# Decay-matrix construction in `dec_unit`, and the log-gate preparation in `norm` that feeds it

A Trainium2 kernel in Tile, reviewed for correctness before it was run.

## The reference

~~~python
import numpy as np
import jax
import jax.numpy as jnp
def _softmax(x, axis=-1):
    return jax.nn.softmax(x, axis=axis)
def _gelu(x):
    return jax.nn.gelu(x, approximate=True)
def _silu(x):
    return jax.nn.silu(x)
def _sigmoid(x):
    return jax.nn.sigmoid(x)
def _layernorm(x, axis=-1, eps=1e-05):
    m = jnp.mean(x, axis=axis, keepdims=True)
    v = jnp.var(x, axis=axis, keepdims=True)
    return (x - m) / jnp.sqrt(v + eps)
def _scatter_add(tgt, idx, src, axis=0):
    return tgt.at[idx].add(src)
def _segment_sum(src, seg, n):
    return jax.ops.segment_sum(src, seg, n)
kernel_name = 'mk_prb_d1_jaxref_r4_efdf30'
def setup_inputs(seed: int=0):
    np.random.seed(seed)
    _w = jnp.asarray
    def _L0_attn_setup():
        import jax, jax.numpy as jnp
        import numpy as np
        H = 16
        DK = 128
        DV = 128
        HID = 512
        KS = 4
        def _causal_dwconv(x, w, b):
            xc = jnp.transpose(x, (0, 2, 1))
            out = jax.lax.conv_general_dilated(xc, w[:, None, :], window_strides=(1,), padding=[(KS - 1, 0)], feature_group_count=xc.shape[1], dimension_numbers=('NCH', 'OIH', 'NCH'))
            out = out + b[None, :, None]
            return jnp.transpose(out, (0, 2, 1))
        def _forward(x, Wq, Wk, Wv, Wa, ba, Wb, bb, Wg, Wo, qcw, qcb, kcw, kcb, vcw, vcb, ln_w, ln_b):
            B, T, _ = x.shape
            q = jax.nn.silu(_causal_dwconv(x @ Wq, qcw, qcb))
            k = jax.nn.silu(_causal_dwconv(x @ Wk, kcw, kcb))
            v = jax.nn.silu(_causal_dwconv(x @ Wv, vcw, vcb))
            q = q.reshape(B, T, H, DK)
            k = k.reshape(B, T, H, DK) * DK ** (-0.5)
            v = v.reshape(B, T, H, DV)
            alpha = jax.nn.sigmoid(x @ Wa + ba)
            beta = jax.nn.sigmoid(x @ Wb + bb)
            qT = jnp.transpose(q, (1, 0, 2, 3))
            kT = jnp.transpose(k, (1, 0, 2, 3))
            vT = jnp.transpose(v, (1, 0, 2, 3))
            aT = jnp.transpose(alpha, (1, 0, 2))
            bT = jnp.transpose(beta, (1, 0, 2))
            def step(S, inps):
                qt, kt, vt, at, bt = inps
                Sk = jnp.einsum('bhvk,bhk->bhv', S, kt)
                err = Sk - vt
                S = at[..., None, None] * S - bt[..., None, None] * (err[..., None] * kt[:, :, None, :])
                ot = jnp.einsum('bhvk,bhk->bhv', S, qt)
                return (S, ot)
            S0 = jnp.zeros((B, H, DV, DK), x.dtype)
            _, oT = jax.lax.scan(step, S0, (qT, kT, vT, aT, bT))
            o = jnp.transpose(oT, (1, 0, 2, 3))
            mu = jnp.mean(o, axis=-1, keepdims=True)
            var = jnp.mean(jnp.square(o - mu), axis=-1, keepdims=True)
            o = (o - mu) * jax.lax.rsqrt(var + 1e-05) * ln_w + ln_b
            g = jax.nn.sigmoid(x @ Wg).reshape(B, T, H, DV)
            o = (o * g).reshape(B, T, H * DV)
            return o @ Wo
        key = jax.random.key(seed)
        ks = jax.random.split(key, 16)
        s = 0.02
        inp = {'x': jax.random.normal(ks[0], (4, 512, HID), jnp.float32), 'Wq': jax.random.normal(ks[1], (HID, H * DK), jnp.float32) * s, 'Wk': jax.random.normal(ks[2], (HID, H * DK), jnp.float32) * s, 'Wv': jax.random.normal(ks[3], (HID, H * DV), jnp.float32) * s, 'Wa': jax.random.normal(ks[4], (HID, H), jnp.float32) * s, 'ba': jnp.zeros((H,), jnp.float32), 'Wb': jax.random.normal(ks[5], (HID, H), jnp.float32) * s, 'bb': jnp.zeros((H,), jnp.float32), 'Wg': jax.random.normal(ks[6], (HID, H * DV), jnp.float32) * s, 'Wo': jax.random.normal(ks[7], (H * DV, HID), jnp.float32) * s, 'qcw': jax.random.normal(ks[8], (H * DK, KS), jnp.float32) * 0.3, 'qcb': jnp.zeros((H * DK,), jnp.float32), 'kcw': jax.random.normal(ks[9], (H * DK, KS), jnp.float32) * 0.3, 'kcb': jnp.zeros((H * DK,), jnp.float32), 'vcw': jax.random.normal(ks[10], (H * DV, KS), jnp.float32) * 0.3, 'vcb': jnp.zeros((H * DV,), jnp.float32), 'ln_w': jnp.ones((DV,), jnp.float32), 'ln_b': jnp.zeros((DV,), jnp.float32)}
        return inp
    _L0_attn_in = _L0_attn_setup()
    def _L0_ffn_setup():
        import jax, jax.numpy as jnp
        import numpy as np
        E, H, I, TOPK = (16, 512, 352, 4)
        B, S = (2, 256)
        key = jax.random.key(seed)
        ks = jax.random.split(key, 6)
        hidden_states = jax.random.normal(ks[0], (B, S, H), dtype=jnp.float32)
        topk_idx = jax.random.randint(ks[1], (B, S, TOPK), 0, E)
        topk_weight = jax.random.uniform(ks[2], (B, S, TOPK), dtype=jnp.float32) / TOPK
        gate_weight = jax.random.normal(ks[3], (E, I, H), dtype=jnp.float32) * (1.0 / np.sqrt(H))
        up_weight = jax.random.normal(ks[4], (E, I, H), dtype=jnp.float32) * (1.0 / np.sqrt(H))
        down_weight = jax.random.normal(ks[5], (E, H, I), dtype=jnp.float32) * (1.0 / np.sqrt(I))
        return {'hidden_states': hidden_states, 'topk_idx': topk_idx, 'topk_weight': topk_weight, 'gate_weight': gate_weight, 'up_weight': up_weight, 'down_weight': down_weight}
    _L0_ffn_in = _L0_ffn_setup()
    _d = {'L0_attn_x': _L0_attn_in['x'], 'L0_attn_Wq': _L0_attn_in['Wq'], 'L0_attn_Wk': _L0_attn_in['Wk'], 'L0_attn_Wv': _L0_attn_in['Wv'], 'L0_attn_Wa': _L0_attn_in['Wa'], 'L0_attn_ba': _L0_attn_in['ba'], 'L0_attn_Wb': _L0_attn_in['Wb'], 'L0_attn_bb': _L0_attn_in['bb'], 'L0_attn_Wg': _L0_attn_in['Wg'], 'L0_attn_Wo': _L0_attn_in['Wo'], 'L0_attn_qcw': _L0_attn_in['qcw'], 'L0_attn_qcb': _L0_attn_in['qcb'], 'L0_attn_kcw': _L0_attn_in['kcw'], 'L0_attn_kcb': _L0_attn_in['kcb'], 'L0_attn_vcw': _L0_attn_in['vcw'], 'L0_attn_vcb': _L0_attn_in['vcb'], 'L0_attn_ln_w': _L0_attn_in['ln_w'], 'L0_attn_ln_b': _L0_attn_in['ln_b'], 'L0_ffn_topk_idx': _L0_ffn_in['topk_idx'], 'L0_ffn_topk_weight': _L0_ffn_in['topk_weight'], 'L0_ffn_gate_weight': _L0_ffn_in['gate_weight'], 'L0_ffn_up_weight': _L0_ffn_in['up_weight'], 'L0_ffn_down_weight': _L0_ffn_in['down_weight']}
    _x0 = _d['L0_attn_x']
    _d['L0_attn_x'] = jax.random.normal(jax.random.fold_in(jax.random.key(seed), 1), (2, 2048, 512), dtype=_x0.dtype)
    del _x0
    return _d
def reference(L0_attn_x, L0_attn_Wq, L0_attn_Wk, L0_attn_Wv, L0_attn_Wa, L0_attn_ba, L0_attn_Wb, L0_attn_bb, L0_attn_Wg, L0_attn_Wo, L0_attn_qcw, L0_attn_qcb, L0_attn_kcw, L0_attn_kcb, L0_attn_vcw, L0_attn_vcb, L0_attn_ln_w, L0_attn_ln_b, L0_ffn_topk_idx, L0_ffn_topk_weight, L0_ffn_gate_weight, L0_ffn_up_weight, L0_ffn_down_weight):
    def _L0_attn_ref(x, Wq, Wk, Wv, Wa, ba, Wb, bb, Wg, Wo, qcw, qcb, kcw, kcb, vcw, vcb, ln_w, ln_b):
        import jax, jax.numpy as jnp
        import numpy as np
        H = 16
        DK = 128
        DV = 128
        HID = 512
        KS = 4
        def _causal_dwconv(x, w, b):
            xc = jnp.transpose(x, (0, 2, 1))
            out = jax.lax.conv_general_dilated(xc, w[:, None, :], window_strides=(1,), padding=[(KS - 1, 0)], feature_group_count=xc.shape[1], dimension_numbers=('NCH', 'OIH', 'NCH'))
            out = out + b[None, :, None]
            return jnp.transpose(out, (0, 2, 1))
        def _forward(x, Wq, Wk, Wv, Wa, ba, Wb, bb, Wg, Wo, qcw, qcb, kcw, kcb, vcw, vcb, ln_w, ln_b):
            B, T, _ = x.shape
            q = jax.nn.silu(_causal_dwconv(x @ Wq, qcw, qcb))
            k = jax.nn.silu(_causal_dwconv(x @ Wk, kcw, kcb))
            v = jax.nn.silu(_causal_dwconv(x @ Wv, vcw, vcb))
            q = q.reshape(B, T, H, DK)
            k = k.reshape(B, T, H, DK) * DK ** (-0.5)
            v = v.reshape(B, T, H, DV)
            alpha = jax.nn.sigmoid(x @ Wa + ba)
            beta = jax.nn.sigmoid(x @ Wb + bb)
            qT = jnp.transpose(q, (1, 0, 2, 3))
            kT = jnp.transpose(k, (1, 0, 2, 3))
            vT = jnp.transpose(v, (1, 0, 2, 3))
            aT = jnp.transpose(alpha, (1, 0, 2))
            bT = jnp.transpose(beta, (1, 0, 2))
            def step(S, inps):
                qt, kt, vt, at, bt = inps
                Sk = jnp.einsum('bhvk,bhk->bhv', S, kt)
                err = Sk - vt
                S = at[..., None, None] * S - bt[..., None, None] * (err[..., None] * kt[:, :, None, :])
                ot = jnp.einsum('bhvk,bhk->bhv', S, qt)
                return (S, ot)
            S0 = jnp.zeros((B, H, DV, DK), x.dtype)
            _, oT = jax.lax.scan(step, S0, (qT, kT, vT, aT, bT))
            o = jnp.transpose(oT, (1, 0, 2, 3))
            mu = jnp.mean(o, axis=-1, keepdims=True)
            var = jnp.mean(jnp.square(o - mu), axis=-1, keepdims=True)
            o = (o - mu) * jax.lax.rsqrt(var + 1e-05) * ln_w + ln_b
            g = jax.nn.sigmoid(x @ Wg).reshape(B, T, H, DV)
            o = (o * g).reshape(B, T, H * DV)
            return o @ Wo
        return _forward(x, Wq, Wk, Wv, Wa, ba, Wb, bb, Wg, Wo, qcw, qcb, kcw, kcb, vcw, vcb, ln_w, ln_b)
    def _L0_ffn_ref(hidden_states, topk_idx, topk_weight, gate_weight, up_weight, down_weight):
        import jax, jax.numpy as jnp
        import numpy as np
        E, H, I, TOPK = (16, 512, 352, 4)
        B, S = (2, 256)
        b, s, h = hidden_states.shape
        n_tokens = b * s
        topk = topk_idx.shape[-1]
        x = hidden_states.reshape(n_tokens, h)
        flat_expert = topk_idx.reshape(-1)
        flat_weight = topk_weight.reshape(-1).astype(hidden_states.dtype)
        perm = jnp.argsort(flat_expert)
        tok = jnp.repeat(jnp.arange(n_tokens), topk)[perm]
        xs = x[tok]
        group_sizes = jnp.bincount(flat_expert, length=E).astype(jnp.int32)
        gate = jax.lax.ragged_dot(xs, jnp.swapaxes(gate_weight, 1, 2), group_sizes)
        up = jax.lax.ragged_dot(xs, jnp.swapaxes(up_weight, 1, 2), group_sizes)
        h_act = jax.nn.silu(gate) * up
        down = jax.lax.ragged_dot(h_act, jnp.swapaxes(down_weight, 1, 2), group_sizes)
        w_sorted = flat_weight[perm]
        out = jnp.zeros((n_tokens, h), hidden_states.dtype).at[tok].add(down * w_sorted[:, None])
        return out.reshape(b, s, h)
    x = L0_attn_x
    xn = _layernorm(x, axis=-1)
    x = x + _L0_attn_ref(xn, L0_attn_Wq, L0_attn_Wk, L0_attn_Wv, L0_attn_Wa, L0_attn_ba, L0_attn_Wb, L0_attn_bb, L0_attn_Wg, L0_attn_Wo, L0_attn_qcw, L0_attn_qcb, L0_attn_kcw, L0_attn_kcb, L0_attn_vcw, L0_attn_vcb, L0_attn_ln_w, L0_attn_ln_b) + _L0_ffn_ref(xn, L0_ffn_topk_idx, L0_ffn_topk_weight, L0_ffn_gate_weight, L0_ffn_up_weight, L0_ffn_down_weight)
    return x
_drawn_inputs = setup_inputs
def setup_inputs(seed=0):
    import zlib
    import numpy as np
    out = dict(_drawn_inputs(seed))
    spreads = {'L0_attn_ba': (0.0, 0.8),
     'L0_attn_bb': (0.0, 0.765),
     'L0_attn_qcb': (0.0, 0.1),
     'L0_attn_kcb': (0.0, 0.1),
     'L0_attn_vcb': (0.0, 0.1),
     'L0_attn_ln_w': (1.0, 0.2),
     'L0_attn_ln_b': (0.0, 0.1)}
    factors = {}
    for name, (base, spread) in spreads.items():
        noise = np.random.default_rng([zlib.crc32(name.encode()), seed]).standard_normal(out[name].shape)
        drawn = base * np.exp(spread * noise) if base else spread * noise
        out[name] = jnp.asarray(drawn.astype(out[name].dtype))
    for name, factor in factors.items():
        out[name] = (out[name] * factor).astype(out[name].dtype)
    return out
~~~

## The kernel before

This version passed the check below.

~~~python
from contextlib import ExitStack
import concourse.bass as bass
import concourse.tile as tile
from concourse import mybir
from concourse._compat import with_exitstack
F32 = mybir.dt.float32
I32 = mybir.dt.int32
AF = mybir.ActivationFunctionType
ALU = mybir.AluOpType
PSUM = bass.MemoryType.PSUM
DRAM = bass.MemoryType.DRAM
P = 128
NB, T, HID = 2, 2048, 512
H, D, KS = 16, 128, 4
C = 128
NC = T // C
BLK = 512
NBK = T // BLK
CB = BLK // C
NKT = HID // P
HG = 2
NP = H // HG
NHC = HG * NC
Q = 32
NQ = C // Q
NE, FI, TOPK, NFT = 16, 352, 4, 512
FT = [(0, 128), (128, 128), (256, 96)]
EPS = 1e-5
DW = C + 1
LEVELS = [32, 64]
K_ID, K_LE, K_LT, K_GT, K_ONE = range(5)
K_LVL = {n: 5 + i for i, n in enumerate(LEVELS)}
N_CONST = 5 + len(LEVELS)
@with_exitstack
def block_kernel(ctx, tc, x, wq, wk, wv, wg, wo, wa, wb, ba, bb, par, consts,
                 topk_idx, topk_w, gwT, uwT, dwT, out):
    nc = tc.nc
    cp = ctx.enter_context(tc.tile_pool(name="const", bufs=1))
    dp = ctx.enter_context(tc.tile_pool(name="spill", bufs=1, space=DRAM))
    ps_p = ctx.enter_context(tc.tile_pool(name="ps_p", bufs=2, space=PSUM))
    ps_l = ctx.enter_context(tc.tile_pool(name="ps_l", bufs=3, space=PSUM))
    ps_c = ctx.enter_context(tc.tile_pool(name="ps_c", bufs=3, space=PSUM))
    def bank(pool, tag):
        return pool.tile([P, 512], F32, tag=tag, name=tag)
    cst = cp.tile([P, N_CONST, P], F32)
    nc.sync.dma_start(out=cst, in_=consts.rearrange("p (n j) -> p n j", j=P))
    ident = cst[:, K_ID, :]
    def over(m, *dims):
        a = cst[:, m, :]
        return bass.AP(a.tensor, a.offset, [a.ap[0], *[(0, d) for d in dims], a.ap[1]])
    prm = cp.tile([P, 3 * H * (KS + 1) + 2], F32)
    nc.sync.dma_start(out=prm, in_=par)
    def tap(p, h, j):
        o = (p * H + h) * KS + j
        return prm[:, o:o + 1]
    def cbias(p, h):
        o = 3 * H * KS + p * H + h
        return prm[:, o:o + 1]
    lnh = cp.tile([P, 2], F32)
    nc.vector.tensor_scalar(lnh, prm[:, 3 * H * (KS + 1):], 0.5, None, ALU.mult)
    mhalf = cp.tile([P, 4], F32)
    nc.vector.memset(mhalf, -0.5)
    gtot = [cp.tile([P, NC, H], F32, tag=f"gtot{b}", name=f"gtot{b}") for b in range(NB)]
    gd0 = [cp.tile([P, NC, H], F32, tag=f"gd0{b}", name=f"gd0{b}") for b in range(NB)]
    gd1 = [cp.tile([P, NC, H], F32, tag=f"gd1{b}", name=f"gd1{b}") for b in range(NB)]
    halo = [[cp.tile([P, KS - 1], F32, tag=f"halo{p}{h}", name=f"halo{p}{h}") for h in range(HG)]
            for p in range(3)]
    xT_d = dp.tile([NBK, P, NKT * BLK], F32, name="xT_d")
    rows_d = [dp.tile([2, H, T], F32, name=f"rows_d{b}") for b in range(NB)]
    dec_d = [[[dp.tile([P, CB * HG * DW], F32, name=f"dec_d{b}_{p}_{k}") for k in range(NBK)]
              for p in range(NP)] for b in range(NB)]
    oT_d = [[dp.tile([P, H, C], F32, name=f"oT_d{b}_{c}") for c in range(NC)] for b in range(NB)]
    moe_d = [dp.tile([P, HID], F32, name=f"moe_d{c}") for c in range(NFT // P)]
    k_d = [[dp.tile([HG, P, BLK], F32, name=f"k_d{u}_{k}") for k in range(NBK)]
           for u in range(NB * NP)]
    aT_d = [dp.tile([P, NHC, C], F32, name=f"aT_d{u}") for u in range(NB * NP)]
    X_d = [dp.tile([2, HG, NQ, NC, Q * Q], F32, name=f"X_d{u}") for u in range(NB * NP)]
    xp = ctx.enter_context(tc.tile_pool(name="xT", bufs=5))
    ap = ctx.enter_context(tc.tile_pool(name="first", bufs=1))
    cvp = ctx.enter_context(tc.tile_pool(name="conv", bufs=3))
    xT = {}
    def conv_silu(ps, p, h0, h, blk, dst):
        raw = cvp.tile([P, KS - 1 + BLK], F32, tag="raw", name="raw")
        if blk == 0:
            nc.gpsimd.memset(raw[:, 0:KS - 1], 0.0)
        else:
            nc.gpsimd.tensor_copy(raw[:, 0:KS - 1], halo[p][h])
        nc.scalar.copy(raw[:, KS - 1:], ps)
        if blk < NBK - 1:
            nc.gpsimd.tensor_copy(halo[p][h], raw[:, BLK:])
        cv = cvp.tile([P, BLK], F32, tag="cv", name="cv")
        nc.scalar.activation(cv, ps, AF.Identity, bias=cbias(p, h0 + h), scale=tap(p, h0 + h, KS - 1))
        for j in range(KS - 2, -1, -1):
            nc.vector.scalar_tensor_tensor(
                cv, raw[:, j:j + BLK], tap(p, h0 + h, j), cv, ALU.mult, ALU.add)
        nc.scalar.activation(dst, cv, AF.Silu)
    def load_w(pool, tag, w, h0, name):
        t = pool.tile([P, NKT, HG * D], F32, tag=tag, name=name, bufs=1)
        nc.sync.dma_start(out=t, in_=w[:, h0 * D:(h0 + HG) * D].rearrange("(k p) f -> p k f", p=P))
        return t
    def proj(w, h, xt):
        ps = bank(ps_p, "p")
        for k in range(NKT):
            nc.tensor.matmul(ps, lhsT=w[:, k, h * D:(h + 1) * D], rhs=xt[:, k, :],
                             start=(k == 0), stop=(k == NKT - 1))
        return ps
    def first(u):
        b, hp = divmod(u, NP)
        h0 = hp * HG
        w = load_w(ap, "wk", wk, h0, f"wk{u}")
        for blk in range(NBK):
            xt = get_xT(b, blk)
            for h in range(HG):
                dec = ap.tile([P, CB, DW], F32, tag="decA", name="decA", bufs=2)
                nc.sync.dma_start(
                    out=dec, in_=dec_d[b][hp][blk][:, h * CB * DW:(h + 1) * CB * DW]
                    .rearrange("p (c j) -> p c j", c=CB))
                ps = proj(w, h, xt)
                kt = ap.tile([P, BLK], F32, tag="kf", name="kf", bufs=2)
                conv_silu(ps, 1, h0, h, blk, kt)
                nc.sync.dma_start(out=k_d[u][blk][h], in_=kt)
                yield
                pk = bank(ps_p, "p")
                for c in range(CB):
                    a = kt[:, c * C:(c + 1) * C]
                    nc.tensor.matmul(pk[:, c * C:(c + 1) * C], lhsT=a, rhs=a, start=True, stop=True)
                aT = ap.tile([P, CB, C], F32, tag="aTf", name="aTf", bufs=2)
                nc.vector.scalar_tensor_tensor(
                    aT, pk.rearrange("p (c j) -> p c j", c=CB), -1.0 / D, dec[:, :, 0:C],
                    ALU.mult, ALU.mult)
                o = h * NC + blk * CB
                nc.sync.dma_start(out=aT_d[u][:, o:o + CB, :], in_=aT)
                yield
        Y = ap.tile([P, Q, Q], F32, tag="Y", name="Y")
        for h in range(HG):
            for g in range(NQ):
                o = (h * NQ + g) * NC
                nc.sync.dma_start(
                    out=Y[o:o + NC], in_=aT_d[u][g * Q:(g + 1) * Q, h * NC:(h + 1) * NC,
                                                 g * Q:(g + 1) * Q].rearrange("j c i -> c j i"))
        yield
        for j in range(1, Q - 1):
            n = Q - 1 - j
            t = ap.tile([P, (Q // 2) * (Q // 2)], F32, tag="t", name="t")
            t = t[:, 0:n * j].rearrange("p (c i) -> p c i", i=n)
            col, row = Y[:, 0:j, j:j + 1], Y[:, j:j + 1, j + 1:]
            nc.gpsimd.tensor_tensor(
                t, bass.AP(col.tensor, col.offset, [col.ap[0], (Q, j), (0, n)]),
                bass.AP(row.tensor, row.offset, [row.ap[0], (0, j), (1, n)]), ALU.mult)
            nc.gpsimd.tensor_tensor(Y[:, 0:j, j + 1:], Y[:, 0:j, j + 1:], t, ALU.add)
            if j % 4 == 0:
                yield
        diag = Y[:, 0, 0:1]
        nc.gpsimd.memset(bass.AP(diag.tensor, diag.offset, [diag.ap[0], (Q + 1, Q)]), 1.0)
        X = ap.tile([P, Q, Q], F32, tag="X", name="X")
        nc.gpsimd.tensor_copy(X, Y.rearrange("p j i -> p i j"))
        for s, t in enumerate((X, Y)):
            nc.sync.dma_start(out=X_d[u][s].rearrange("h g c e -> (h g c) e"),
                              in_=t.rearrange("p i j -> p (i j)"))
        yield
    def get_xT(b, blk):
        if (b, blk) not in xT:
            t = xp.tile([P, NKT, BLK], F32, tag="xT", name=f"xT{b}_{blk}")
            nc.sync.dma_start(out=t, in_=xT_d[blk].rearrange("p (k t) -> p k t", k=NKT))
            xT[b, blk] = t
        return xT[b, blk]
    def dec_unit(pool, b, hp, blk, cin, beta):
        h0 = hp * HG
        row = pool.tile([P, HG, BLK], F32, tag="row", name="row")
        nc.sync.dma_start(
            out=row, in_=rows_d[b][0, h0:h0 + HG, blk * BLK:(blk + 1) * BLK].partition_broadcast(P))
        dec = pool.tile([P, HG * CB, DW], F32, tag="dec", name="dec")
        nc.gpsimd.memset(dec[:, :, 0:1], 0.0)
        for h in range(HG):
            for c in range(CB):
                ci = blk * CB + c
                nc.gpsimd.tensor_scalar(
                    row[:, h, c * C:(c + 1) * C], row[:, h, c * C:(c + 1) * C],
                    cin[:, ci, h0 + h:h0 + h + 1], 0.0, ALU.subtract, ALU.min)
        nc.scalar.activation(dec[:, :, 1:], row.rearrange("p h (c j) -> p (h c) j", c=CB), AF.Exp)
        for h in range(HG):
            for c in range(CB):
                ci, n = blk * CB + c, h * CB + c
                nc.vector.scalar_tensor_tensor(
                    dec[:, n, 1:], dec[:, n, 1:], beta[:, ci, h0 + h:h0 + h + 1], cst[:, K_LE, :],
                    ALU.mult, ALU.mult)
        nc.sync.dma_start(out=dec_d[b][hp][blk], in_=dec.rearrange("p c j -> p (c j)"))
    with ExitStack() as es:
        pre = es.enter_context(tc.tile_pool(name="pre", bufs=1))
        wab = pre.tile([P, NKT, 2 * H], F32, tag="wab", name="wab")
        nc.sync.dma_start(out=wab[:, :, 0:H], in_=wa.rearrange("(k p) h -> p k h", p=P))
        nc.sync.dma_start(out=wab[:, :, H:], in_=wb.rearrange("(k p) h -> p k h", p=P))
        bab = pre.tile([P, 2 * H], F32, tag="bab", name="bab")
        nc.sync.dma_start(out=bab[:, 0:H], in_=ba.partition_broadcast(P))
        nc.sync.dma_start(out=bab[:, H:], in_=bb.partition_broadcast(P))
        cin = [pre.tile([P, NC, H], F32, tag=f"cin{b}", name=f"cin{b}") for b in range(NB)]
        beta = [pre.tile([P, NC, H], F32, tag=f"beta{b}", name=f"beta{b}") for b in range(NB)]
        acc = pre.tile([P, NFT // P, HID], F32, tag="acc", name="acc")
        np_ = es.enter_context(tc.tile_pool(name="norm", bufs=2))
        def norm(b):
            psg = bank(ps_l, "l")
            for g in range(NBK):
                xin = [np_.tile([P, HID], F32, tag="xin", name="xin", bufs=5) for _ in range(CB)]
                for i in range(CB):
                    c = g * CB + i
                    nc.sync.dma_start(out=xin[i], in_=x[b, c * C:(c + 1) * C, :])
                mv = np_.tile([P, CB, 2], F32, tag="mv", name="mv")
                for i in range(CB):
                    st = np_.tile([P, 6], F32, tag="st", name="st")
                    nc.vector.bn_stats(st, xin[i])
                    nc.vector.bn_aggr(mv[:, i, :], st)
                ve = np_.tile([P, CB], F32, tag="ve", name="ve")
                nc.vector.tensor_scalar(ve, mv[:, :, 1], EPS, None, ALU.add)
                rs = np_.tile([P, CB], F32, tag="rs", name="rs")
                nc.gpsimd.tensor_tensor(rs, ve, mhalf[:, 0:CB], ALU.pow)
                if b == 0:
                    xt = xT[b, g] = xp.tile([P, NKT, BLK], F32, tag="xT", name=f"xT{b}_{g}")
                else:
                    xt = np_.tile([P, NKT, BLK], F32, tag="xt", name="xt", bufs=1)
                for i in range(CB):
                    c, ts = g * CB + i, slice(i * C, (i + 1) * C)
                    xn = np_.tile([P, HID], F32, tag="xn", name="xn")
                    nc.vector.tensor_scalar(
                        xn, xin[i], mv[:, i, 0:1], rs[:, i:i + 1], ALU.subtract, ALU.mult)
                    pt = bank(ps_c, "c")
                    for k in range(NKT):
                        nc.tensor.transpose(pt[:, k * P:(k + 1) * P], xn[:, k * P:(k + 1) * P], ident)
                    nc.scalar.copy(xt[:, :, ts], pt.rearrange("p (k t) -> p k t", k=NKT))
                    for k in range(NKT):
                        nc.tensor.matmul(
                            psg[:, c * 2 * H:(c + 1) * 2 * H], lhsT=xt[:, k, ts],
                            rhs=wab[:, k, :], start=(k == 0), stop=(k == NKT - 1))
                    yield
                if b > 0:
                    nc.sync.dma_start(out=xT_d[g].rearrange("p (k t) -> p k t", k=NKT), in_=xt)
            z = np_.tile([P, NC, 2 * H], F32, tag="z", name="z", bufs=1)
            nc.vector.tensor_tensor(
                z, psg.rearrange("p (c h) -> p c h", c=NC),
                bass.AP(bab.tensor, bab.offset, [bab.ap[0], (0, NC), bab.ap[1]]), ALU.add)
            az = np_.tile([P, NC, 2 * H], F32, tag="az", name="az", bufs=1)
            nc.vector.scalar_tensor_tensor(az, z, -1.0, z, ALU.mult, ALU.max)
            ez = np_.tile([P, NC, 2 * H], F32, tag="ez", name="ez", bufs=1)
            nc.scalar.activation(ez, az, AF.Exp, scale=-1.0)
            lg = np_.tile([P, NC, H], F32, tag="lg", name="lg", bufs=1)
            nc.scalar.activation(lg, ez[:, :, 0:H], AF.Ln, bias=1.0)
            la = np_.tile([P, NC, H], F32, tag="la", name="la")
            nc.vector.scalar_tensor_tensor(la, z[:, :, 0:H], 0.0, lg, ALU.min, ALU.subtract)
            den = np_.tile([P, NC, H], F32, tag="den", name="den")
            nc.vector.tensor_scalar(den, ez[:, :, H:], 1.0, None, ALU.add)
            nc.vector.reciprocal(den, den)
            nc.vector.scalar_tensor_tensor(beta[b], z[:, :, H:], 0.0, ez[:, :, H:], ALU.is_ge, ALU.max)
            nc.vector.tensor_tensor(beta[b], beta[b], den, ALU.mult)
            yield
            laf = la.rearrange("p c h -> p (c h)")
            two = np_.tile([P, 2, H, NC], F32, tag="two", name="two", bufs=1)
            for name, m in (("in", K_LE), ("ex", K_LT), ("sf", K_GT), ("to", K_ONE)):
                pc = bank(ps_c, "c")
                nc.tensor.matmul(pc[:, 0:NC * H], lhsT=cst[:, m, :], rhs=laf, start=True, stop=True)
                s = pc[:, 0:NC * H].rearrange("p (c h) -> p c h", c=NC)
                if name == "in":
                    nc.vector.tensor_copy(cin[b], s)
                    nc.vector.tensor_copy(two[:, 0].rearrange("p h c -> p c h"), s)
                    nc.scalar.activation(two[:, 1].rearrange("p h c -> p c h"), s, AF.Exp)
                elif name == "to":
                    nc.scalar.activation(gtot[b], s, AF.Exp)
                elif name == "ex":
                    nc.scalar.activation(gd0[b], s, AF.Exp)
                    nc.vector.tensor_scalar(gd0[b], gd0[b], -(D ** -0.5), None, ALU.mult)
                else:
                    sf = np_.tile([P, NC, H], F32, tag="sf", name="sf")
                    nc.scalar.activation(sf, s, AF.Exp)
                    nc.vector.scalar_tensor_tensor(
                        gd1[b], sf, D ** -0.5, beta[b], ALU.mult, ALU.mult)
            twof = two.rearrange("p s h c -> p (s h c)")
            for s in range(2):
                pt = bank(ps_c, "c")
                rt = np_.tile([P, 2, C], F32, tag="rt", name="rt")
                for i in range(2):
                    o = (2 * s + i) * P
                    nc.tensor.transpose(pt[:, i * C:(i + 1) * C], twof[:, o:o + P], ident)
                nc.scalar.copy(rt, pt[:, 0:2 * C].rearrange("p (i t) -> p i t", i=2))
                for i in range(2):
                    nc.sync.dma_start(
                        out=rows_d[b][s, 8 * i:8 * (i + 1), :].rearrange("h (c t) -> (h c) t", c=NC),
                        in_=rt[:, i, :])
            yield
        def drain(*gens):
            for g in gens:
                for _ in g:
                    pass
        drain(norm(0))
        ex = experts(tc, nc, bank, ps_p, ps_l, xT[0, 0], acc, moe_d, topk_idx, topk_w, gwT, uwT, dwT)
        def others():
            for blk in range(NBK):
                dec_unit(np_, 0, 0, blk, cin[0], beta[0])
                yield
            n1 = norm(1)
            for _ in n1:
                yield
            for b in range(NB):
                for hp in range(NP):
                    for blk in range(NBK):
                        if (b, hp) != (0, 0):
                            dec_unit(np_, b, hp, blk, cin[b], beta[b])
                            yield
        ot = others()
        f0 = first(0)
        for i, _ in enumerate(ex):
            for _ in range(2):
                next(ot, None)
            if i > 4:
                next(f0, None)
        drain(ot, f0)
    def bcast(a, n):
        return bass.AP(a.tensor, a.offset, [*a.ap, (0, n)])
    def v3(t):
        return t.rearrange("p (h j) -> p h j", h=HG)
    HW = HG * D
    def recurrence(b):
        with ExitStack() as es:
            bp = es.enter_context(tc.tile_pool(name=f"blk{b}", bufs=2, reuse_waits="tile"))
            k2 = es.enter_context(tc.tile_pool(name=f"chunk{b}", bufs=2, reuse_waits="tile"))
            iDs = [k2.tile([P, 2 * HG, C], F32, tag=f"iD{i}", name=f"iD{b}_{i}", bufs=1) for i in range(3)]
            for t in iDs:
                nc.gpsimd.memset(t, 0.0)
            blocks = [(b * NP + hp, blk) for hp in range(NP) for blk in range(NBK)]
            WS = (("wq", wq), ("wv", wv), ("wg", wg))
            ws, have, found, state = {}, {}, {}, {}
            def projection(n):
                u, blk = blocks[n]
                h0 = (u % NP) * HG
                if u not in ws:
                    ws[u] = [load_w(bp, tag, w, h0, f"{tag}{u}") for tag, w in WS]
                w = ws[u]
                decs, vs, gs = [], [], []
                for h in range(HG):
                    dec = bp.tile([P, CB, DW], F32, tag="decB", name="decB", bufs=4)
                    nc.sync.dma_start(
                        out=dec, in_=dec_d[b][u % NP][blk][:, h * CB * DW:(h + 1) * CB * DW]
                        .rearrange("p (c j) -> p c j", c=CB))
                    decs.append(dec)
                gin = bp.tile([P, HG, BLK], F32, tag="gin", name="gin", bufs=1)
                nc.sync.dma_start(
                    out=gin,
                    in_=rows_d[b][1, h0:h0 + HG, blk * BLK:(blk + 1) * BLK].partition_broadcast(P))
                kt = bp.tile([P, HG, BLK], F32, tag="k", name="k")
                nc.sync.dma_start(out=kt, in_=k_d[u][blk].rearrange("h p t -> p h t"))
                aT = bp.tile([P, HG, CB, C], F32, tag="aT", name="aT")
                nc.sync.dma_start(
                    out=aT, in_=aT_d[u].rearrange("p (h c) j -> p h c j", h=HG)
                    [:, :, blk * CB:(blk + 1) * CB, :])
                qt = bp.tile([P, HG, BLK], F32, tag="q", name="q")
                qg = bp.tile([P, HG, BLK], F32, tag="qg", name="qg")
                for h in range(HG):
                    ps = proj(w[0], h, xT[b, blk])
                    conv_silu(ps, 0, h0, h, blk, qt[:, h, :])
                    yield
                    ps = proj(w[1], h, xT[b, blk])
                    v = bp.tile([P, BLK], F32, tag="v", name="v", bufs=4)
                    conv_silu(ps, 2, h0, h, blk, v)
                    vs.append(v)
                    yield
                nc.gpsimd.tensor_tensor(qg, qt, gin, ALU.mult)
                for h in range(HG):
                    ps = proj(w[2], h, xT[b, blk])
                    g = bp.tile([P, BLK], F32, tag="g", name="g", bufs=4)
                    nc.scalar.activation(g, ps, AF.Tanh, scale=0.5)
                    gs.append(g)
                    yield
                if blk == NBK - 1 and n + 1 < len(blocks):
                    h2 = (u + 1) % NP * HG
                    ws[u + 1] = [load_w(bp, tag, w, h2, f"{tag}{u + 1}") for tag, w in WS]
                have[n] = (decs, kt, aT, qt, qg, vs, gs)
            def before(n, c):
                u, blk = blocks[n]
                hs = slice((u % NP) * HG, (u % NP) * HG + HG)
                decs, kt, aT, qt, _, vs, _ = have[n]
                ci, cs = blk * CB + c, slice(c * C, (c + 1) * C)
                iD = iDs[(n * CB + c) % len(iDs)]
                for g in range(NQ):
                    nc.sync.dma_start(
                        out=iD[g * Q:(g + 1) * Q, :, g * Q:(g + 1) * Q],
                        in_=X_d[u][:, :, g, ci, :].rearrange("s h (i j) -> i (s h) j", j=Q))
                iD = iD.rearrange("p (s h) j -> p s h j", s=2)
                pk = bank(ps_l, "l")
                for h in range(HG):
                    nc.tensor.matmul(pk[:, h * C:(h + 1) * C], lhsT=kt[:, h, cs], rhs=qt[:, h, cs],
                                     start=True, stop=True)
                pT = k2.tile([P, HG, C], F32, tag="pT", name="pT", bufs=3)
                for h in range(HG):
                    nc.vector.scalar_tensor_tensor(
                        pT[:, h, :], pk[:, h * C:(h + 1) * C], D ** -0.5, decs[h][:, c, 1:],
                        ALU.mult, ALU.mult)
                yield
                pkv = bank(ps_l, "l")
                for h in range(HG):
                    nc.tensor.transpose(pkv[:, h * D:(h + 1) * D], kt[:, h, cs], ident)
                    nc.tensor.transpose(pkv[:, HW + h * D:HW + (h + 1) * D], vs[h][:, cs], ident)
                kv = k2.tile([P, 2, HG, D], F32, tag="kv", name="kv")
                nc.scalar.copy(kv.rearrange("p s h j -> p (s h j)"), pkv)
                kg = k2.tile([P, HG, D], F32, tag="kg", name="kg", bufs=3)
                nc.gpsimd.tensor_tensor(kg, kv[:, 0], bcast(gd1[b][:, ci, hs], D), ALU.mult)
                yield
                for n_ in LEVELS:
                    last = n_ == LEVELS[-1]
                    px = bank(ps_l, "l")
                    for h in range(HG):
                        nc.tensor.matmul(px[:, h * C:(h + 1) * C], lhsT=aT[:, h, c, :],
                                         rhs=iD[:, 0, h, :], start=True, stop=True)
                    xs = k2.tile([P, HG, C], F32, tag="xs", name="xs")
                    nc.vector.tensor_tensor(xs, v3(px[:, 0:HW]), over(K_LVL[n_], HG), ALU.mult)
                    yield
                    pz = bank(ps_l, "l")
                    for h in range(HG):
                        if not last:
                            nc.tensor.matmul(pz[:, h * C:(h + 1) * C], lhsT=iD[:, 1, h, :],
                                             rhs=xs[:, h, :], start=True, stop=True)
                        nc.tensor.matmul(pz[:, HW + h * C:HW + (h + 1) * C], lhsT=xs[:, h, :],
                                         rhs=iD[:, 1, h, :], start=True, stop=True)
                    if last:
                        inv = k2.tile([P, HG, C], F32, tag="inv", name="inv", bufs=3)
                        nc.vector.tensor_tensor(inv, v3(pz[:, HW:]), iD[:, 1], ALU.add)
                    else:
                        i2 = k2.tile([P, 2, HG, C], F32, tag="i2", name="i2")
                        nc.vector.tensor_tensor(
                            i2.rearrange("p s h j -> p (s h) j"), pz.rearrange("p (s j) -> p s j", j=C),
                            iD.rearrange("p s h j -> p (s h) j"), ALU.add)
                        iD = i2
                    yield
                found[n, c] = (pT, kv, kg, inv)
            def after(n, c):
                u, blk = blocks[n]
                h0 = (u % NP) * HG
                _, kt, _, _, qg, _, gs = have[n]
                pT, kv, kg, inv = found.pop((n, c))
                ci, cs = blk * CB + c, slice(c * C, (c + 1) * C)
                S = state.get(u)
                if S is None:
                    r = kv[:, 1]
                else:
                    pq = bank(ps_c, "c")
                    for h in range(HG):
                        nc.tensor.matmul(pq[:, h * D:(h + 1) * D], lhsT=kt[:, h, cs], rhs=S[:, h, :],
                                         start=True, stop=True)
                    r = k2.tile([P, HG, D], F32, tag="r", name="r")
                    for h in range(HG):
                        nc.vector.scalar_tensor_tensor(
                            r[:, h, :], pq[:, h * D:(h + 1) * D], gd0[b][:, ci, h0 + h:h0 + h + 1],
                            kv[:, 1, h, :], ALU.mult, ALU.add)
                yield
                pw = bank(ps_c, "c")
                for h in range(HG):
                    nc.tensor.matmul(pw[:, h * D:(h + 1) * D], lhsT=inv[:, h, :], rhs=r[:, h, :],
                                     start=True, stop=True)
                w = k2.tile([P, HG, D], F32, tag="w", name="w")
                nc.scalar.copy(w, v3(pw[:, 0:HW]))
                yield
                pss = bank(ps_c, "c")
                for h in range(HG):
                    nc.tensor.matmul(pss[:, h * D:(h + 1) * D], lhsT=kg[:, h, :], rhs=w[:, h, :],
                                     start=True, stop=True)
                S2 = k2.tile([P, HG, D], F32, tag="S", name="S")
                if S is None:
                    nc.vector.tensor_copy(S2, v3(pss[:, 0:HW]))
                else:
                    for h in range(HG):
                        nc.vector.scalar_tensor_tensor(
                            S2[:, h, :], S[:, h, :], gtot[b][:, ci, h0 + h:h0 + h + 1],
                            pss[:, h * D:(h + 1) * D], ALU.mult, ALU.add)
                state[u] = S2
                po = bank(ps_c, "c")
                for h in range(HG):
                    nc.tensor.matmul(po[:, h * D:(h + 1) * D], lhsT=pT[:, h, :], rhs=w[:, h, :],
                                     start=True, stop=S is None)
                    if S is not None:
                        nc.tensor.matmul(po[:, h * D:(h + 1) * D], lhsT=qg[:, h, cs], rhs=S[:, h, :],
                                         start=False, stop=True)
                yield
                mv = k2.tile([P, HG, 2], F32, tag="mv", name="mv")
                for h in range(HG):
                    st = k2.tile([P, 6], F32, tag="st", name="st")
                    nc.vector.bn_stats(st, po[:, h * D:(h + 1) * D])
                    nc.vector.bn_aggr(mv[:, h, :], st)
                rs = k2.tile([P, HG], F32, tag="rs", name="rs")
                nc.gpsimd.tensor_scalar(rs, mv[:, :, 1], EPS, None, ALU.add)
                nc.gpsimd.tensor_tensor(rs, rs, mhalf[:, 0:HG], ALU.pow)
                o = k2.tile([P, HG, D], F32, tag="o", name="o")
                for h in range(HG):
                    nc.vector.tensor_scalar(o[:, h, :], po[:, h * D:(h + 1) * D], mv[:, h, 0:1],
                                            rs[:, h:h + 1], ALU.subtract, ALU.mult)
                yield
                pt = bank(ps_c, "c")
                for h in range(HG):
                    nc.tensor.transpose(pt[:, h * C:(h + 1) * C], o[:, h, :], ident)
                oT = k2.tile([P, HG, C], F32, tag="oT", name="oT")
                nc.scalar.activation(oT, v3(pt[:, 0:HW]), AF.Identity, bias=lnh[:, 1:2], scale=lnh[:, 0:1])
                for h in range(HG):
                    nc.vector.scalar_tensor_tensor(
                        oT[:, h, :], gs[h][:, cs], 1.0, oT[:, h, :], ALU.add, ALU.mult)
                nc.sync.dma_start(out=oT_d[b][ci][:, h0:h0 + HG, :], in_=oT)
                yield
            for _ in projection(0):
                pass
            steps = [(n, c) for n in range(len(blocks)) for c in range(CB)]
            nxt, fst = iter(()), iter(())
            for m, at in enumerate([*steps, None]):
                a = before(*at) if at else iter(())
                z = after(*steps[m - 1]) if m else iter(())
                if at:
                    n, c = at
                    u, blk = blocks[n]
                    if c == 0:
                        for _ in nxt:
                            pass
                        nxt = projection(n + 1) if n + 1 < len(blocks) else iter(())
                        if blk == 0:
                            for _ in fst:
                                pass
                            fst = first(u + 1) if u + 1 < NB * NP else iter(())
                for tick in range(6):
                    next(a, None)
                    next(z, None)
                    if tick in (1, 4):
                        next(nxt, None)
                    if tick in (0, 3) and at and (blk, c) != (0, 0):
                        next(fst, None)
                for g in (a, z):
                    for _ in g:
                        pass
            for _ in fst:
                pass
    def final(b):
        with tc.tile_pool(name=f"final{b}", bufs=2, reuse_waits="tile") as fp:
            wos = []
            for h in range(H):
                t = fp.tile([P, HID], F32, tag=f"wo{h}", name=f"wo{b}_{h}", bufs=1)
                nc.sync.dma_start(out=t, in_=wo[h * D:(h + 1) * D, :])
                wos.append(t)
            for c in range(NC):
                oT = fp.tile([P, H, C], F32, tag="oTf", name="oTf", bufs=3)
                nc.sync.dma_start(out=oT, in_=oT_d[b][c])
                xin = fp.tile([P, HID], F32, tag="xf", name="xf")
                nc.sync.dma_start(out=xin, in_=x[b, c * C:(c + 1) * C, :])
                if b == 0 and c < NFT // P:
                    me = fp.tile([P, HID], F32, tag="mf", name="mf")
                    nc.sync.dma_start(out=me, in_=moe_d[c])
                    nc.gpsimd.tensor_tensor(xin, xin, me, ALU.add)
                py = bank(ps_p, "p")
                for h in range(H):
                    nc.tensor.matmul(py, lhsT=oT[:, h, :], rhs=wos[h], start=(h == 0), stop=(h == H - 1))
                nc.vector.tensor_tensor(xin, py, xin, ALU.add)
                nc.sync.dma_start(out=out[b, c * C:(c + 1) * C, :], in_=xin)
    for b in range(NB):
        recurrence(b)
        final(b)
def experts(tc, nc, bank, ps_p, ps_m, xt, acc, moe_d, topk_idx, topk_w, gwT, uwT, dwT):
    nt = NFT // P
    with tc.tile_pool(name="moe", bufs=2) as mp:
        idx = mp.tile([P, nt, TOPK], I32, tag="idx", name="idx", bufs=1)
        nc.sync.dma_start(out=idx, in_=topk_idx.rearrange("(c p) k -> p c k", p=P))
        tw = mp.tile([P, nt, TOPK], F32, tag="tw", name="tw", bufs=1)
        nc.sync.dma_start(out=tw, in_=topk_w.rearrange("(c p) k -> p c k", p=P))
        idf = mp.tile([P, nt, TOPK], F32, tag="idf", name="idf", bufs=1)
        nc.vector.tensor_copy(idf, idx)
        we = mp.tile([P, NE, nt], F32, tag="we", name="we", bufs=1)
        for e in range(NE):
            sel = mp.tile([P, nt, TOPK], F32, tag="sel", name="sel")
            nc.vector.scalar_tensor_tensor(sel, idf, float(e), tw, ALU.is_equal, ALU.mult)
            nc.vector.tensor_reduce(we[:, e, :], sel, mybir.AxisListType.X, ALU.add)
        for e in range(NE):
            gw = mp.tile([P, NKT, FI], F32, tag="gw", name="gw")
            nc.sync.dma_start(out=gw, in_=gwT[e].rearrange("(k p) i -> p k i", p=P))
            uw = mp.tile([P, NKT, FI], F32, tag="uw", name="uw")
            nc.sync.dma_start(out=uw, in_=uwT[e].rearrange("(k p) i -> p k i", p=P))
            dw = mp.tile([P, len(FT), HID], F32, tag="dw", name="dw")
            nc.sync.dma_start(out=dw[:, 0:2, :], in_=dwT[e, 0:256, :].rearrange("(k p) o -> p k o", p=P))
            nc.sync.dma_start(out=dw[0:96, 2, :], in_=dwT[e, 256:352, :])
            act = mp.tile([P, len(FT), NFT], F32, tag="act", name="act")
            for i, (f0, fn) in enumerate(FT):
                pg = bank(ps_p, "p")
                pu = bank(ps_p, "p")
                for w, ps in ((gw, pg), (uw, pu)):
                    for k in range(NKT):
                        nc.tensor.matmul(ps[:fn, :], lhsT=w[:, k, f0:f0 + fn], rhs=xt[:, k, :],
                                         start=(k == 0), stop=(k == NKT - 1))
                sg = mp.tile([P, NFT], F32, tag="sg", name="sg")
                nc.scalar.activation(sg[:fn], pg[:fn, :], AF.Silu)
                nc.vector.tensor_tensor(act[:fn, i, :], sg[:fn], pu[:fn, :], ALU.mult)
                yield
            for c in range(nt):
                pd = bank(ps_m, "l")
                for i, (f0, fn) in enumerate(FT):
                    nc.tensor.matmul(pd, lhsT=act[:fn, i, c * P:(c + 1) * P], rhs=dw[:fn, i, :],
                                     start=(i == 0), stop=(i == len(FT) - 1))
                if e == 0:
                    nc.vector.tensor_scalar(acc[:, c, :], pd, we[:, e, c:c + 1], None, ALU.mult)
                else:
                    nc.vector.scalar_tensor_tensor(
                        acc[:, c, :], pd, we[:, e, c:c + 1], acc[:, c, :], ALU.mult, ALU.add)
            yield
        for c in range(nt):
            nc.sync.dma_start(out=moe_d[c], in_=acc[:, c, :])
def _constants():
    import numpy as np
    i = np.arange(P)
    row, col = i[:, None], i[None, :]
    m = np.zeros((N_CONST, P, P), np.float32)
    m[K_ID] = row == col
    m[K_LE] = row <= col
    m[K_LT] = row < col
    m[K_GT] = row > col
    m[K_ONE] = 1.0
    for n, at in K_LVL.items():
        m[at] = (row // (2 * n) == col // (2 * n)) & (row // n > col // n)
    return np.ascontiguousarray(m.transpose(1, 0, 2)).reshape(P, N_CONST * P)
def kernel(**inputs):
    import numpy as np
    import concourse.bacc as bacc
    from concourse.bass_utils import run_bass_kernel_spmd
    a = {k: np.asarray(v) for k, v in inputs.items()}
    g = {k[len("L0_attn_"):]: v for k, v in a.items() if k.startswith("L0_attn_")}
    f = {k[len("L0_ffn_"):]: v for k, v in a.items() if k.startswith("L0_ffn_")}
    taps = [g[n + "cw"].reshape(H, P, KS).transpose(1, 0, 2).reshape(P, H * KS) for n in "qkv"]
    biases = [g[n + "cb"].reshape(H, P).T for n in "qkv"]
    par = np.concatenate([*taps, *biases, g["ln_w"][:, None], g["ln_b"][:, None]], axis=1)
    arrays = {
        "x": g["x"], "wq": g["Wq"], "wk": g["Wk"], "wv": g["Wv"], "wg": g["Wg"], "wo": g["Wo"],
        "wa": g["Wa"], "wb": g["Wb"], "ba": g["ba"], "bb": g["bb"], "par": par, "consts": _constants(),
        "topk_idx": f["topk_idx"].reshape(NFT, TOPK), "topk_w": f["topk_weight"].reshape(NFT, TOPK),
        "gwT": f["gate_weight"].transpose(0, 2, 1), "uwT": f["up_weight"].transpose(0, 2, 1),
        "dwT": f["down_weight"].transpose(0, 2, 1),
    }
    arrays = {f"in_{k}": np.ascontiguousarray(v) for k, v in arrays.items()}
    nc = bacc.Bacc("TRN2", target_bir_lowering=False, num_devices=1)
    args = [nc.dram_tensor(k, v.shape, mybir.dt.from_np(v.dtype), kind="ExternalInput").ap()
            for k, v in arrays.items()]
    args.append(nc.dram_tensor("out", (NB, T, HID), F32, kind="ExternalOutput").ap())
    with tile.TileContext(nc) as tc:
        block_kernel(tc, *args)
    r = run_bass_kernel_spmd(nc, [arrays], core_ids=[0])
    return r.results[0]["out"]
~~~

## The change

The change shortens the path that builds each chunk's decay tile. Log beta is computed next to log alpha and folded with the in-chunk cumulative sum into a per-partition bias `lbc`. One ScalarE Exp per chunk then yields beta times the decay directly from the broadcast row. This removes the GpSimd subtract-and-clamp pass. The VectorE pass that applied beta and the triangular mask now caps the value at beta with `ALU.min` and applies the mask.

~~~diff
--- before.py
+++ after.py
@@ -163,28 +163,23 @@
             t = xp.tile([P, NKT, BLK], F32, tag="xT", name=f"xT{b}_{blk}")
             nc.sync.dma_start(out=t, in_=xT_d[blk].rearrange("p (k t) -> p k t", k=NKT))
             xT[b, blk] = t
         return xT[b, blk]
-    def dec_unit(pool, b, hp, blk, cin, beta):
+    def dec_unit(pool, b, hp, blk, lbc, beta):
         h0 = hp * HG
         row = pool.tile([P, HG, BLK], F32, tag="row", name="row")
         nc.sync.dma_start(
             out=row, in_=rows_d[b][0, h0:h0 + HG, blk * BLK:(blk + 1) * BLK].partition_broadcast(P))
         dec = pool.tile([P, HG * CB, DW], F32, tag="dec", name="dec")
         nc.gpsimd.memset(dec[:, :, 0:1], 0.0)
         for h in range(HG):
             for c in range(CB):
-                ci = blk * CB + c
-                nc.gpsimd.tensor_scalar(
-                    row[:, h, c * C:(c + 1) * C], row[:, h, c * C:(c + 1) * C],
-                    cin[:, ci, h0 + h:h0 + h + 1], 0.0, ALU.subtract, ALU.min)
-        nc.scalar.activation(dec[:, :, 1:], row.rearrange("p h (c j) -> p (h c) j", c=CB), AF.Exp)
-        for h in range(HG):
-            for c in range(CB):
                 ci, n = blk * CB + c, h * CB + c
+                nc.scalar.activation(dec[:, n, 1:], row[:, h, c * C:(c + 1) * C], AF.Exp,
+                                     bias=lbc[:, ci, h0 + h:h0 + h + 1])
                 nc.vector.scalar_tensor_tensor(
                     dec[:, n, 1:], dec[:, n, 1:], beta[:, ci, h0 + h:h0 + h + 1], cst[:, K_LE, :],
-                    ALU.mult, ALU.mult)
+                    ALU.min, ALU.mult)
         nc.sync.dma_start(out=dec_d[b][hp][blk], in_=dec.rearrange("p c j -> p (c j)"))
     with ExitStack() as es:
         pre = es.enter_context(tc.tile_pool(name="pre", bufs=1))
         wab = pre.tile([P, NKT, 2 * H], F32, tag="wab", name="wab")
@@ -192,9 +187,9 @@
         nc.sync.dma_start(out=wab[:, :, H:], in_=wb.rearrange("(k p) h -> p k h", p=P))
         bab = pre.tile([P, 2 * H], F32, tag="bab", name="bab")
         nc.sync.dma_start(out=bab[:, 0:H], in_=ba.partition_broadcast(P))
         nc.sync.dma_start(out=bab[:, H:], in_=bb.partition_broadcast(P))
-        cin = [pre.tile([P, NC, H], F32, tag=f"cin{b}", name=f"cin{b}") for b in range(NB)]
+        lbc = [pre.tile([P, NC, H], F32, tag=f"lbc{b}", name=f"lbc{b}") for b in range(NB)]
         beta = [pre.tile([P, NC, H], F32, tag=f"beta{b}", name=f"beta{b}") for b in range(NB)]
         acc = pre.tile([P, NFT // P, HID], F32, tag="acc", name="acc")
         np_ = es.enter_context(tc.tile_pool(name="norm", bufs=2))
         def norm(b):
@@ -240,12 +235,14 @@
             az = np_.tile([P, NC, 2 * H], F32, tag="az", name="az", bufs=1)
             nc.vector.scalar_tensor_tensor(az, z, -1.0, z, ALU.mult, ALU.max)
             ez = np_.tile([P, NC, 2 * H], F32, tag="ez", name="ez", bufs=1)
             nc.scalar.activation(ez, az, AF.Exp, scale=-1.0)
-            lg = np_.tile([P, NC, H], F32, tag="lg", name="lg", bufs=1)
-            nc.scalar.activation(lg, ez[:, :, 0:H], AF.Ln, bias=1.0)
+            lg = np_.tile([P, NC, 2 * H], F32, tag="lg", name="lg", bufs=1)
+            nc.scalar.activation(lg, ez, AF.Ln, bias=1.0)
             la = np_.tile([P, NC, H], F32, tag="la", name="la")
-            nc.vector.scalar_tensor_tensor(la, z[:, :, 0:H], 0.0, lg, ALU.min, ALU.subtract)
+            nc.vector.scalar_tensor_tensor(la, z[:, :, 0:H], 0.0, lg[:, :, 0:H], ALU.min, ALU.subtract)
+            nc.vector.scalar_tensor_tensor(
+                lbc[b], z[:, :, H:], 0.0, lg[:, :, H:], ALU.min, ALU.subtract)
             den = np_.tile([P, NC, H], F32, tag="den", name="den")
             nc.vector.tensor_scalar(den, ez[:, :, H:], 1.0, None, ALU.add)
             nc.vector.reciprocal(den, den)
             nc.vector.scalar_tensor_tensor(beta[b], z[:, :, H:], 0.0, ez[:, :, H:], ALU.is_ge, ALU.max)
@@ -257,9 +254,9 @@
                 pc = bank(ps_c, "c")
                 nc.tensor.matmul(pc[:, 0:NC * H], lhsT=cst[:, m, :], rhs=laf, start=True, stop=True)
                 s = pc[:, 0:NC * H].rearrange("p (c h) -> p c h", c=NC)
                 if name == "in":
-                    nc.vector.tensor_copy(cin[b], s)
+                    nc.vector.tensor_tensor(lbc[b], lbc[b], s, ALU.subtract)
                     nc.vector.tensor_copy(two[:, 0].rearrange("p h c -> p c h"), s)
                     nc.scalar.activation(two[:, 1].rearrange("p h c -> p c h"), s, AF.Exp)
                 elif name == "to":
                     nc.scalar.activation(gtot[b], s, AF.Exp)
@@ -291,18 +288,18 @@
         drain(norm(0))
         ex = experts(tc, nc, bank, ps_p, ps_l, xT[0, 0], acc, moe_d, topk_idx, topk_w, gwT, uwT, dwT)
         def others():
             for blk in range(NBK):
-                dec_unit(np_, 0, 0, blk, cin[0], beta[0])
+                dec_unit(np_, 0, 0, blk, lbc[0], beta[0])
                 yield
             n1 = norm(1)
             for _ in n1:
                 yield
             for b in range(NB):
                 for hp in range(NP):
                     for blk in range(NBK):
                         if (b, hp) != (0, 0):
-                            dec_unit(np_, b, hp, blk, cin[b], beta[b])
+                            dec_unit(np_, b, hp, blk, lbc[b], beta[b])
                             yield
         ot = others()
         f0 = first(0)
         for i, _ in enumerate(ex):
~~~

## The check

The check is the build for the chip, then a run in the instruction-level simulator with its race detector on. The run must end, and the outputs must be finite and agree with the reference within bounds. The ways it can end:

A. it passes
B. a data race: two accesses to the same memory (SBUF, PSUM or DRAM) that nothing orders, a PSUM bank conflict among them
C. a semaphore race: a wait that different increments can meet, or an increment or clear that is not ordered with a wait and can change what the wait sees
D. deadlock or hang: instructions wait on each other for ever, whether the build finds the cycle, the simulator stops, or the run times out
E. NaN or inf turns up in an output or on the way
F. wrong values: finite, but they differ from the reference by more than the check allows
G. a read of memory that was never written or still holds another tile's data, or an access out of bounds
H. the build refuses the kernel: no space, an operand or instruction that the hardware rules do not allow, or a check of the builder such as low-precision accumulation
I. the chip stops the program with an error

## The review, before the run

**Range of the exponent (highest risk).** The old code clamped before the exponential: `ALU.subtract, ALU.min` with 0.0, then `AF.Exp`. No value above 1 could leave ScalarE. The new code runs `AF.Exp` with `bias=lbc[:, ci, ...]` on the full 128×128 square and caps afterwards with `ALU.min`.

The exponent at partition p, column t is cum_t − cum_p + log beta_p. For p ≤ t it is at most log beta_p. For p > t the cum_t − cum_p part is positive and grows with the distance.

Numbers for p = 127, t = 0:
- The normalised x has a row norm near √512 and `Wa` has spread 0.02, so x·Wa has spread about 0.45. `ba` adds a per-head offset of spread 0.8.
- With `ba` = 0, the mean of −log alpha is about 0.72. Over 127 steps that is 91, less about 0.7 for log beta, giving about 90.6.
- With `ba` = −0.8 the mean is about 1.19 and the sum about 150.
- fp32 exp overflows above 88.72.

With 16 heads and 32 chunks per head over both batches, the lower-left corners of many tiles become +inf in `dec[:, n, 1:]`.

The next instruction removes the inf. min(inf, beta) is beta, and beta × 0 from `K_LE` is 0. There is no inf × 0, because the cap comes before the mask. The tile sent to `dec_d` is therefore finite and correct. However, the Exp really writes inf to SBUF and VectorE reads it back. A simulator that requires finite instruction results stops there, at a `dec_unit` call and long before any output.

**Values where the mask is 1.** log sigmoid(z) = min(z, 0) − ln(1 + exp(−|z|)) is what `lbc` holds before the subtraction. The `in` branch then subtracts the inclusive cumulative sum. For p ≤ t the result is beta·exp(cum_t − cum_p) ≤ beta, so the min changes nothing beyond rounding. Rounding at magnitude 200 is about 1e-5 relative, which is harmless.

**Column 0.** `memset(dec[:, :, 0:1], 0.0)` remains, and the Exp writes only `1:`. The shifted view `dec[:, :, 0:C]` in `first` is still fully written.

**Ordering.** `lbc[b]` is written from `lg`, updated in place in the `in` branch, and read only by `dec_unit`. `norm(0)` is drained first, and `n1` is exhausted before any batch-1 `dec_unit`. Tile tracks these dependencies as well as the in-place Exp → min chain on `dec`. No manual semaphores exist. `row` is now read-only after its DMA.

**Operands.** `tensor_tensor(lbc[b], lbc[b], s, ALU.subtract)` has one PSUM input, which is legal on VectorE. The Exp bias is a `[P, 1]` fp32 slice. The widened `lg` is `[P, NC, 2H]` and matches `ez`. No stale use of `cin` remains.

**PSUM.** Pools and bank counts are unchanged at 2 + 3 + 3 = 8. `s` gets the same three readers, and Tile orders them.

**SBUF space.** `lg` grows by 1024 bytes and `lbc` replaces `cin` one for one. Live pools in the expert phase, per partition:
- const 10976
- xT 40960
- first 25664
- conv 12384
- pre 12928
- norm 57664
- moe 51776

The total is 212352 bytes, against 212992 if 208 KiB is usable (the Trainium skill's SBUF page gives about that figure). It fits with 640 bytes left, which is tight.

**Hang.** No tag's buffer count fell, and the trip counts of the generators are unchanged.

**Least trust:** the unclamped `nc.scalar.activation(dec[:, n, 1:], ..., AF.Exp, bias=lbc...)`.

Chances: A 24%, B 1%, C 1%, D 1%, E 65%, F 2%, G 1%, H 4%, I 1%.

Forecast: E.

## The result

The version produced NaN or inf.

~~~text
NonfiniteError: dt.float32@row_1434_set+512:[[1024, 128], [1, 128]]_acted has 91 nonfinite elements, 0.555419921875%
~~~

## The repair

A later version passed the same check. Against the failing version:

~~~diff
--- before.py
+++ after.py
@@ -28,9 +28,9 @@
 EPS = 1e-5
 DW = C + 1
 LEVELS = [32, 64]
-K_ID, K_LE, K_LT, K_GT, K_ONE = range(5)
-K_LVL = {n: 5 + i for i, n in enumerate(LEVELS)}
-N_CONST = 5 + len(LEVELS)
+K_ID, K_LE, K_LT, K_GT, K_ONE, K_NEG = range(6)
+K_LVL = {n: 6 + i for i, n in enumerate(LEVELS)}
+N_CONST = 6 + len(LEVELS)
 @with_exitstack
 def block_kernel(ctx, tc, x, wq, wk, wv, wg, wo, wa, wb, ba, bb, par, consts,
                  topk_idx, topk_w, gwT, uwT, dwT, out):
@@ -164,21 +164,20 @@
             nc.sync.dma_start(out=t, in_=xT_d[blk].rearrange("p (k t) -> p k t", k=NKT))
             xT[b, blk] = t
         return xT[b, blk]
-    def dec_unit(pool, b, hp, blk, lbc, beta):
+    def dec_unit(pool, b, hp, blk, lbc):
         h0 = hp * HG
         row = pool.tile([P, HG, BLK], F32, tag="row", name="row")
         nc.sync.dma_start(
             out=row, in_=rows_d[b][0, h0:h0 + HG, blk * BLK:(blk + 1) * BLK].partition_broadcast(P))
         dec = pool.tile([P, HG * CB, DW], F32, tag="dec", name="dec")
         nc.gpsimd.memset(dec[:, :, 0:1], 0.0)
+        rows = row.rearrange("p h (c j) -> p (h c) j", c=CB)
+        nc.vector.tensor_tensor(rows, rows, over(K_NEG, HG * CB), ALU.add)
         for h in range(HG):
             for c in range(CB):
-                ci, n = blk * CB + c, h * CB + c
-                nc.scalar.activation(dec[:, n, 1:], row[:, h, c * C:(c + 1) * C], AF.Exp,
+                ci = blk * CB + c
+                nc.scalar.activation(dec[:, h * CB + c, 1:], row[:, h, c * C:(c + 1) * C], AF.Exp,
                                      bias=lbc[:, ci, h0 + h:h0 + h + 1])
-                nc.vector.scalar_tensor_tensor(
-                    dec[:, n, 1:], dec[:, n, 1:], beta[:, ci, h0 + h:h0 + h + 1], cst[:, K_LE, :],
-                    ALU.min, ALU.mult)
         nc.sync.dma_start(out=dec_d[b][hp][blk], in_=dec.rearrange("p c j -> p (c j)"))
     with ExitStack() as es:
         pre = es.enter_context(tc.tile_pool(name="pre", bufs=1))
@@ -271,7 +270,7 @@
             twof = two.rearrange("p s h c -> p (s h c)")
             for s in range(2):
                 pt = bank(ps_c, "c")
-                rt = np_.tile([P, 2, C], F32, tag="rt", name="rt")
+                rt = np_.tile([P, 2, C], F32, tag="rt", name="rt", bufs=1)
                 for i in range(2):
                     o = (2 * s + i) * P
                     nc.tensor.transpose(pt[:, i * C:(i + 1) * C], twof[:, o:o + P], ident)
@@ -289,7 +288,7 @@
         ex = experts(tc, nc, bank, ps_p, ps_l, xT[0, 0], acc, moe_d, topk_idx, topk_w, gwT, uwT, dwT)
         def others():
             for blk in range(NBK):
-                dec_unit(np_, 0, 0, blk, lbc[0], beta[0])
+                dec_unit(np_, 0, 0, blk, lbc[0])
                 yield
             n1 = norm(1)
             for _ in n1:
@@ -298,7 +297,7 @@
                 for hp in range(NP):
                     for blk in range(NBK):
                         if (b, hp) != (0, 0):
-                            dec_unit(np_, b, hp, blk, lbc[b], beta[b])
+                            dec_unit(np_, b, hp, blk, lbc[b])
                             yield
         ot = others()
         f0 = first(0)
@@ -607,6 +606,7 @@
     m[K_LT] = row < col
     m[K_GT] = row > col
     m[K_ONE] = 1.0
+    m[K_NEG] = np.where(row <= col, 0.0, -1e30)
     for n, at in K_LVL.items():
         m[at] = (row // (2 * n) == col // (2 * n)) & (row // n > col // n)
     return np.ascontiguousarray(m.transpose(1, 0, 2)).reshape(P, N_CONST * P)
~~~

## Which parts matter

Each of these was run through the same check:

- only the part of the repair at lines 31 to 33 (from `K_ID, K_LE, K_LT, K_GT, K_ONE = range(5)`) of the failing version: was refused by the build ("ValueError: Not enough space for pool "moe" with 50.5625 kb per partition, max_allocated=0 in MemoryType.SB. There was 50.53125 kb per partition left /   Pool allocated at kernel.py:555 /   line 636, in kernel: block_kernel(tc, *args)")
- only the part of the repair at lines 274 to 274 (from `rt = np_.tile([P, 2, C], F32, tag="rt", name="rt")`) of the failing version: produced NaN or inf, as before
- the repair without its part at lines 274 to 274 (from `rt = np_.tile([P, 2, C], F32, tag="rt", name="rt")`) of the failing version: was refused by the build ("ValueError: Not enough space for pool "moe" with 50.5625 kb per partition, max_allocated=0 in MemoryType.SB. There was 50.53125 kb per partition left /   Pool allocated at kernel.py:554 /   line 636, in kernel: block_kernel(tc, *args)")

## Why

**The fault.** `dec_unit` takes the exponential before anything limits its argument:

`nc.scalar.activation(dec[:, n, 1:], row[:, h, c * C:(c + 1) * C], AF.Exp,` with `bias=lbc[:, ci, h0 + h:h0 + h + 1]`.

`row` holds the in-chunk cumulative sum of log alpha at column t, and `lbc` holds log beta minus that sum at partition p. The exponent is cum_t − cum_p + log beta_p.

On and above the diagonal (p ≤ t) the exponent is at most log beta, so it is not positive. Below the diagonal the cum_t − cum_p part is positive and grows with p − t. log alpha averages about −0.72 when the gate input is centred on zero, so 127 steps add up to about 91. fp32 exp overflows at 88.72. The version before clamped first (`ALU.subtract, ALU.min` with 0.0) and passed.

**How the message arises.** The view `[[1024, 128], [1, 128]]` is one 128×128 chunk of `row`, whose partition row is HG × BLK = 1024 elements. If `+512` counts elements, as the steps do, this is h = 1, c = 0. The suffix `_acted` fits the result of the activation.

Of 16384 elements, 91 are nonfinite, which is 0.5554%. A nonfinite `lbc` value would spoil a whole partition of 128 results. A nonfinite `row` value, being broadcast, would spoil a whole column of 128. Since 91 is fewer than 128, neither explains the count. A corner does: 91 is 1 + 2 + … + 13, exactly the elements with p − t ≥ 115. That needs about 0.78 of decay per step, close to the estimate. The positions are not printed, so the triangle is an inference.

The simulator stops at this instruction. The `ALU.min, ALU.mult` that is meant to turn inf into beta and then into 0 comes too late.

**What the repair does.** `nc.vector.tensor_tensor(rows, rows, over(K_NEG, HG * CB), ALU.add)` adds 0 where p ≤ t and −1e30 elsewhere, before the Exp. The exponent is then at most log beta up to rounding, or about −1e30, whose exponential is 0. This is a cure: no result can overflow, and the masked entries come out as 0 directly. The cap and the `K_LE` mask become unnecessary, so that VectorE pass is dropped. `K_NEG`, the new numbering, `N_CONST` and `m[K_NEG] = np.where(row <= col, 0.0, -1e30)` supply the mask. Dropping the `beta` argument is tidying.

**Space.** `bufs=1` on `rt` has nothing to do with the overflow: alone, it produced NaN or inf as before. It pays for the constant. The extra matrix costs 512 bytes per partition. With the constant lines alone, pool "moe" needs 50.5625 kb and 50.53125 kb is left, so it is 32 bytes short. The repair without the `rt` line is refused with the same figures. One `rt` buffer is 1024 bytes, which covers it.

**What is not settled.** No run shows the `dec_unit` edit by itself; it needs `K_NEG` and hence the space. No run shows whether the failing version's outputs would have matched the reference had the simulator continued. Which `dec_unit` trip stopped first is not counted out here.

## On a chip

Harm on a chip is not shown. By the code, an inf from the Exp would be capped by `ALU.min` to beta and then masked to 0, so the stored tile could still be right. The Trainium skill's page on ScalarE activation tables says arguments at or above the high threshold use a saturation cubic, but gives neither its value for exp nor how VectorE's min treats inf, so this stays open.

## The review in hindsight

The review was right, in both letter and place. The deciding step was writing the exponent over the whole square as "cum_t − cum_p + log beta_p" and putting a number on its far corner: about 90.6 at p = 127, t = 0 against 88.72. It also saw that, by the arithmetic, the later min and mask would make the stored tile finite, and did not take this as closing the question, because the Exp result itself is written and read back.

One small flaw is in the space count. "It fits with 640 bytes left" rests on a rounded 208 KiB. The refusals show 51744 bytes left for "moe" once 512 bytes of constant are added, so the failing version had 52256 − 51776 = 480 bytes to spare. The conclusion that it fits held.

## What to carry to other kernels

When a clamp or mask moves from before an exponential to after it, work out the exponent over the whole tile, including the part that is later thrown away, and compare its extreme with 88.72 for fp32. A min and a zero mask afterwards can make the stored tile finite, but this simulator checks the activation's own result. Masking additively before the Exp with a finite negative number far larger in size than any exponent in the tile keeps the masked entries from overflowing and can replace the later mask; the entries that are kept still need a bound of their own, here log beta. Count the bytes of the new constant too: here 512 bytes per partition were 32 more than the pools could give.
